# A change to a kernel

A Trainium2 kernel in raw Bass. Each change is traced through the code before it is run; then its result is given, and at the end why.

## The inputs

From the reference program:

~~~python
kernel_name = 'mk_pixart_resid_d2_seqx_r8_27b010'
~~~

The reference program's inputs, by name, type and shape:

~~~text
x: float32 [16, 128, 128]
ctx_1024: float32 [16, 128, 128]
condB_tau: float32 [16]
fside_BxS2_0: float32 [16, 128]
L0_xcond_Wq: float32 [128, 128]
L0_xcond_bq: float32 [128]
L0_xcond_Wk: float32 [128, 128]
L0_xcond_bk: float32 [128]
L0_xcond_Wv: float32 [128, 128]
L0_xcond_bv: float32 [128]
L0_xcond_Wo: float32 [128, 128]
L0_xcond_bo: float32 [128]
L0_ffn_Wg: float32 [128, 8]
L0_ffn_W1: float32 [8, 128, 512]
L0_ffn_b1: float32 [8, 512]
L0_ffn_W2: float32 [8, 512, 128]
L0_ffn_b2: float32 [8, 128]
L1_xcond_Wq: float32 [128, 128]
L1_xcond_bq: float32 [128]
L1_xcond_Wk: float32 [128, 128]
L1_xcond_bk: float32 [128]
L1_xcond_Wv: float32 [128, 128]
L1_xcond_bv: float32 [128]
L1_xcond_Wo: float32 [128, 128]
L1_xcond_bo: float32 [128]
L1_ffn_Wg: float32 [128, 8]
L1_ffn_bg: float32 [8]
L1_ffn_W1: float32 [8, 128, 512]
L1_ffn_b1: float32 [8, 512]
L1_ffn_W2: float32 [8, 512, 128]
L1_ffn_b2: float32 [8, 128]
~~~

## The kernel

This version passes the check below. Parts that the changes do not touch are left out, as marked.

~~~python
from contextlib import ExitStack
import numpy as np
import concourse.bass as bass
from concourse import mybir
F32 = mybir.dt.float32
F32R = mybir.dt.float32r
ALU = mybir.AluOpType
ACT = mybir.ActivationFunctionType
AX = mybir.AxisListType
P = 128
LAYERS = 2
BATCHES = 16
GROUP = 4
GROUPS = BATCHES // GROUP
GT = GROUP * P
TOKENS = BATCHES * P
HEADS = 16
HD = P // HEADS
HG = 4
HROWS = P // HG
UNITS = HG
EXPERTS = 8
FF = 512
FC = FF // P
# ... lines 25 to 29 left out
VW = 16
HW = 32
Y_BANKS = 2
ROW_ONE, ROW_MAX = 3 * HD, 3 * HD + 2
B1_ROWS = EXPERTS * FC
# ... lines 35 to 79 stand in the diff
for layer_, order_ in enumerate(ORDER):
    USES += [p for p in order_ if p[0] in MISC] + [("acc", layer_, g_) for g_ in range(GROUPS)]
MISC_USE = {piece: n for n, piece in enumerate(USES)}
def build(nc, x, ctx_in, tau, delta, wts, b1, bqk, bv, bo, wg, bg, w1, w2, b2, out):
    stack = ExitStack()
    with stack:
        def sb(name, shape, dt=F32):
            return stack.enter_context(nc.sbuf_tensor(name, shape, dt))
        def sem(name):
            return stack.enter_context(nc.semaphore(name))
        def f32(ap):
            return ap.bitcast(F32)
        X = sb("X", [P, BATCHES, P])
# ... lines 93 to 104 stand in the diff
        tau_sc = sb("tau_sc", [P, BATCHES])
        tau_raw = sb("tau_raw", [P, BATCHES])
# ... lines 107 to 113 stand in the diff
        bg_all = sb("bg_all", [P, EXPERTS])
        b2_sb = sb("b2_sb", [2 * EXPERTS, LAYERS, P])
        lower = sb("lower", [P, EXPERTS, EXPERTS])
        stats, mv = sb("stats", [P, GROUP, 6]), sb("mv", [P, GROUP, 2])
        var_eps, rstd = sb("var_eps", [P, GROUP]), sb("rstd", [P, GROUP])
        minus_half = sb("minus_half", [P, GROUP])
        xn = sb("xn", [P, GROUP, P])
# ... lines 121 to 150 stand in the diff
        bank = [stack.enter_context(nc.psum_tensor(f"bank{n}", [P, 512], F32)) for n in range(8)]
        a_bank, b_bank, pv_bank, misc_bank = bank[0:2], bank[2:4], bank[4], bank[5:8]
        h_bank, y_bank, gate_bank = bank[0:2], bank[2:4], bank[4]
        in_small, in_w = sem("in_small"), sem("in_w")
        in_x = [sem(f"in_x{g}") for g in range(GROUPS)]
        in_ctx = [sem(f"in_ctx{g}") for g in range(GROUPS)]
        in_rows, out_done = sem("in_rows"), sem("out_done")
        ident_ready = sem("ident_ready")
        const_ready = sem("const_ready")
        sel_ready = sem("sel_ready")
        delta_ready, extra_ready = sem("delta_ready"), sem("extra_ready")
        misc_full = sem("misc_full")
        misc_done = [sem(f"misc_done{n}") for n in range(MISC_BANKS)]
        hi_ready = sem("hi_ready")
        var_ready, rstd_ready = sem("var_ready"), sem("rstd_ready")
# ... lines 166 to 174 stand in the diff
        w1_ready, w2_ready = sem("w1_ready"), sem("w2_ready")
        h_full, h_free = sem("h_full"), sem("h_free")
        hh_ready, hl_ready, pl_ready = sem("hh_ready"), sem("hl_ready"), sem("pl_ready")
        y_full, y_free = sem("y_full"), sem("y_free")
        rows_ready = sem("rows_ready")
        gate_full, gate_free = sem("gate_full"), sem("gate_free")
        weighted_ready, acc_ready = sem("weighted_ready"), sem("acc_ready")
        def hidden_part(part, slot):
            return big[:, slot, part, :, :]
        def q_tile(g):
            return big[:, g % 2, 0, :, :]
        def k_tile(g):
            return big[:, g % 2, 1, :, :]
        def misc(piece):
            n = MISC_USE[piece]
            return misc_bank[n % MISC_BANKS], n
        def wait_full(eng, n):
            eng.wait_ge(misc_full, n + 1)
        def wait_done(eng, piece):
            n = MISC_USE[piece]
            eng.wait_ge(misc_done[n % MISC_BANKS], n // MISC_BANKS + 1)
        def done(n):
            return misc_done[n % MISC_BANKS]
        UPL = BATCHES * UNITS
# ... lines 199 to 202 left out
        def _(sp):
            for layer in range(LAYERS):
                for k in range(4):
                    sp.dma_start(w_raw[:, layer, k, :], wts[layer][k]).then_inc(in_w, 16)
            for layer in range(LAYERS):
                sp.dma_start(rows_raw[layer * B1_ROWS:(layer + 1) * B1_ROWS, :],
                             b1[layer].rearrange("e (c p) -> (e c) p", p=P)).then_inc(in_rows, 16)
                for k in range(2):
                    r = LAYERS * B1_ROWS + 2 * layer + k
                    sp.dma_start(rows_raw[r:r + 1, :], bqk[layer][k].rearrange("(a n) -> a n", a=1)).then_inc(in_rows, 16)
            for g in range(GROUPS):
                bs = slice(g * GROUP, (g + 1) * GROUP)
                sp.dma_start(X[:, bs, :], x[bs].rearrange("b t d -> t b d")).then_inc(in_x[g], 16)
                sp.dma_start(ctx_raw[:, bs, :], ctx_in[bs].rearrange("b t d -> t b d")).then_inc(in_ctx[g], 16)
            def load_expert(layer, e, slot):
                sp.dma_start(w1_raw[:, slot, :], w1[layer][e]).then_inc(w_load[slot], 16)
                sp.dma_start(w2_raw[:, slot, :, :], w2[layer][e].rearrange("(c p) d -> p c d", p=P)).then_inc(w_load[slot], 16)
            for slot in range(2):
                load_expert(0, slot, slot)
            sp.wait_ge(delta_ready, 2)
# ... lines 223 to 230 stand in the diff
                        sp.wait_ge(w2_ready, it * 2 + (first + slot + 1))
                        load_expert(layer, it * 2 + (2 + slot), slot)
                if layer + 1 < LAYERS:
                    for slot in range(2):
                        sp.wait_ge(w2_ready, first + EXPERTS - 2 + slot + 1)
                        load_expert(layer + 1, slot, slot)
            for g in range(GROUPS):
                wait_done(sp, ("acc", LAYERS - 1, g))
                bs = slice(g * GROUP, (g + 1) * GROUP)
                sp.dma_start(out[bs].rearrange("b t d -> t b d"), X[:, bs, :]).then_inc(out_done, 16)
            sp.wait_ge(out_done, 16 * GROUPS)
        @block.gpsimd
        def _(pool):
            pool.sem_inc(pl_ready, 1)
            pool.memset(ident[:, :], 0.0).then_inc(pool_step, 1)
            pool.wait_ge(pool_step, 1)
            pool.affine_select(out=ident[:, :], in_=ident[:, :], compare_op=ALU.not_equal, fill=1.0,
                               base=0, pattern=[[-1, P]], channel_multiplier=1).then_inc(ident_ready, 1)
            pool.memset(minus_half[:, :], -0.5).then_inc(const_ready, 1)
            pool.memset(lower[:, :, :], 1.0).then_inc(pool_step, 1)
            pool.wait_ge(pool_step, 2)
            pool.affine_select(out=lower[:, :, :], in_=lower[:, :, :], compare_op=ALU.is_gt, fill=0.0, base=0,
# ... lines 253 to 267 stand in the diff
                    if kind in ("ln1a", "ln2a"):
                        pool.wait_ge(var_ready, LN_INDEX[piece] + 1)
                        pool.tensor_tensor(rstd[:, :], var_eps[:, :], minus_half[:, :], ALU.pow).then_inc(rstd_ready, 1)
                    if kind == "ln1b":
                        pool.wait_ge(xn_ready, LN_INDEX[("ln1a", layer, g)] + 1)
                        if g == 0 and layer == 0:
                            pool.wait_ge(in_small, 16 * N_SMALL)
                        bs = slice(g * GROUP, (g + 1) * GROUP)
# ... lines 276 to 281 stand in the diff
                            split_weights(k, 0)
                    if kind in ("kp", "qp"):
                        k = int(kind == "qp")
                        n = SPLIT_INDEX[piece]
                        if n >= 2:
                            last = ("qs" if k else "ks", *SPLITS[n - 2][1:], HG - 1)
                            wait_full(pool, MISC_USE[last])
                        pool.wait_ge(part_hi_ready, n + 1)
                        pool.tensor_tensor(part_lo[:, k, :], full[:, k, :], f32(part_hi[:, k, :]),
                                           ALU.subtract).then_inc(part_lo_ready, 1)
# ... lines 292 to 298 stand in the diff
                        pool.wait_ge(hh_ready, it * (per * FC) + (layer * HPL + u * FC + c + 1))
                        pool.tensor_tensor(hidden_part(1, u % 2)[:, c, :], hidden[:, c % 2, :],
# ... lines 301 to 310 stand in the diff
                    for k, unit in enumerate(units):
                        if k < len(follow):
                            split_odd(*follow[k])
                        accumulate(*unit)
                        if k % GROUPS in (1, 2) and not (k >= GROUPS and last_pair and layer + 1 == LAYERS):
# ... lines 316 to 323 left out
        def _(pe):
            def claim(piece):
                b, n = misc(piece)
                if n >= MISC_BANKS:
                    pe.wait_ge(misc_done[n % MISC_BANKS], n // MISC_BANKS)
                return b
# ... lines 330 to 333 left out
            def tokens(b):
                return slice(b * P, (b + 1) * P)
            pe.wait_ge(ident_ready, 1)
            pe.wait_ge(in_w, 16 * 4 * LAYERS)
            for layer in range(LAYERS):
                dst = claim(("wT", layer))
                for k in range(4):
                    last = pe.transpose(dst[:, k * P:(k + 1) * P], w_raw[:, layer, k, :], ident[:, :])
# ... lines 342 to 345 left out
            for layer in range(LAYERS):
# ... lines 347 to 350 left out
                for piece in ORDER[layer]:
                    kind = piece[0]
                    g = b = piece[2]
                    grp = slice(g * GT, (g + 1) * GT)
                    if kind == "ctxT":
                        pe.wait_ge(in_ctx[g], 16)
                        dst = claim(piece)
                        for t in range(GROUP):
                            last = pe.transpose(dst[:, tokens(t)], ctx_raw[:, g * GROUP + t, :], ident[:, :])
                        last.then_inc(misc_full, 1)
                    elif kind in ("xT1", "xT2"):
                        pe.wait_ge(xn_ready, LN_INDEX[("ln" + kind[2] + "a", layer, g)] + 1)
                        dst = claim(piece)
                        for t in range(GROUP):
                            last = pe.transpose(dst[:, tokens(t)], xn[:, t, :], ident[:, :])
# ... lines 366 to 372 left out
                    elif kind == "qp":
                        wait_done(pe, ("xT1", layer, g))
                        dst = claim(piece)
                        product(dst[:, :], w_hi[:, layer, 0, :], w_lo[:, layer, 0, :],
                                xt_hi[:, grp], xt_lo[:, grp]).then_inc(misc_full, 1)
                    elif kind == "vp":
                        dst = claim(piece)
                        for t in range(GROUP):
                            at = tokens(g * GROUP + t)
                            last = product(dst[:, tokens(t)], ctx_hi[:, at], ctx_lo[:, at],
                                           w_hi[:, layer, 2, :], w_lo[:, layer, 2, :])
                        last.then_inc(misc_full, 1)
                    elif kind in ("qs", "ks"):
                        j = piece[3]
                        k = int(kind == "qs")
                        if j == 0:
                            pe.wait_ge(part_lo_ready, SPLIT_INDEX[("qp" if k else "kp", layer, g)] + 1)
                            pe.wait_ge(sel_ready, 1)
# ... lines 391 to 397 stand in the diff
                        grp_ = b // GROUP
# ... lines 399 to 418 stand in the diff
                        n = layer * UPL + b * UNITS + i
                        if i == 0:
                            wait_done(pe, ("mT", layer, b))
                        if n >= 2:
                            pe.wait_ge(b_free, n - 1)
                        rows = slice(HROWS * i, HROWS * (i + 1))
                        at = tokens(b % GROUP)
                        for j in range(HG):
                            last = pe.matmul(b_bank[n % 2][:, j * P:(j + 1) * P], k_tile(b // GROUP)[rows, j, at],
                                             q2[rows, b % 2, j, :], start=True, stop=True)
                        last.then_inc(b_full, 1)
                    elif kind == "PV":
# ... lines 431 to 433 left out
                        if i == 0:
                            if b % GROUP == 0:
                                wait_done(pe, ("vp", layer, b // GROUP))
                            pe.wait_ge(pv_free, layer * BATCHES + b)
                        for j in range(HG):
                            last = pe.matmul(pv_bank[HW * i:HW * i + VW, j * P:(j + 1) * P],
# ... lines 440 to 443 left out
                    elif kind == "pT":
                        pe.wait_ge(pv_free, layer * BATCHES + b + 1)
                        dst = claim(piece)
                        for j in range(HG):
                            last = pe.transpose(dst[:, j * P:(j + 1) * P], heads_t[:, j * P:(j + 1) * P], ident[:, :])
# ... lines 449 to 466 left out
                    elif kind == "gT":
                        pe.wait_ge(gates_ready, layer * GROUPS + g + 1)
                        dst = claim(piece)
                        for t in range(GROUP):
                            last = pe.transpose(dst[0:2 * EXPERTS, tokens(t)],
                                                gates[:, :, :, g * GROUP + t].rearrange("p k e -> p (k e)"), ident[:, :])
                        last.then_inc(misc_full, 1)
                    elif kind == "b2":
                        wait_done(pe, ("gT", layer, g))
                        dst = claim(piece)
                        for t in range(GROUP):
                            last = pe.matmul(dst[:, tokens(t)], f32(gates_t[:, tokens(g * GROUP + t)]), b2_sb[:, layer, :],
# ... lines 479 to 483 left out
                def hidden_chunk(it, slot, g, c):
# ... lines 485 to 489 left out
                    cs, ts = slice(c * P, (c + 1) * P), slice(g * GT, (g + 1) * GT)
                    product(dst, w1_hi[:, slot, cs], w1_lo[:, slot, cs], xt_hi[:, ts], xt_lo[:, ts]).then_inc(h_full, 1)
                def output_part(it, slot, g, c):
# ... lines 493 to 500 left out
                    hi, lo = hidden_part(0, u % 2)[:, c, :], hidden_part(1, u % 2)[:, c, :]
                    pe.matmul(dst, w2_hi[:, slot, c, :], hi, start=(c == 0), stop=False)
                    pe.matmul(dst, w2_lo[:, slot, c, :], hi, start=False, stop=False)
                    last = pe.matmul(dst, w2_hi[:, slot, c, :], lo, start=False, stop=(c == FC - 1))
                    if c == FC - 1:
                        last.then_inc(y_full, 1)
                def spread_gates(it, slot, g):
# ... lines 508 to 510 left out
                    pe.matmul(gate_bank[:, :], ones[:, :], gate_rows[:, u % 2, :],
                              start=True, stop=True).then_inc(gate_full, 1)
                def add_up(g):
                    piece = ("acc", layer, g)
# ... lines 515 to 521 stand in the diff
                    follow = units[1:] + ([] if last_pair else [(it + 1, 0, 0)])
                    for k, unit in enumerate(units):
                        spread_gates(*unit)
# ... lines 525 to 538 left out
        def _(act):
# ... lines 540 to 554 left out
            def hi_part(piece):
                src, n = misc(piece)
# ... lines 557 to 559 left out
            def split_weights(k, slot):
                raw, hi = ((w1_raw, w1_hi), (w2_raw, w2_hi))[k]
                src, dst = raw[:, slot], hi[:, slot]
                if k:
                    src, dst = (a.rearrange("p c d -> p (c d)") for a in (src, dst))
# ... lines 565 to 567 left out
            src, n = misc(("rT",))
            wait_full(act, n)
            act.activation(cols[:, 0:N_ROWS], src[:, 0:N_ROWS], ACT.Copy).then_inc(done(n), 1)
            for layer in range(LAYERS):
                for piece in ORDER[layer]:
# ... lines 573 to 580 left out
                    elif kind in ("kp", "qp"):
                        k = int(kind == "qp")
                        n = SPLIT_INDEX[piece]
                        if n >= 2:
# ... lines 585 to 590 stand in the diff
                        if piece[3] == 0:
                            act.wait_ge(sel_ready, 1)
                        act.activation(q_tile(g)[:, piece[3], :], src[:, :], ACT.Identity,
                                       bias=one_cols[:, 0:1]).then_inc(done(n), 1)
                    elif kind == "B":
                        i = piece[3]
                        n = layer * UPL + b * UNITS + i
                        act.wait_ge(b_full, n + 1)
                        if i == 0 and layer * BATCHES + b >= 2:
                            act.wait_ge(pv_full, layer * BATCHES + b - 1)
                        act.activation(probs[:, b % 2, i, :, :].rearrange("p j l -> p (j l)"), b_bank[n % 2][:, :],
                                       ACT.Exp).then_inc(b_free, 1)
                    elif kind == "PV" and piece[3] == UNITS - 1:
                        act.wait_ge(pv_full, layer * BATCHES + b + 1)
                        if layer * BATCHES + b >= 1:
                            lb = layer * BATCHES + b - 1
                            wait_full(act, MISC_USE[("pT", lb // BATCHES, lb % BATCHES)])
                        act.activation(heads_t[:, :], pv_bank[:, :], ACT.Copy).then_inc(pv_free, 1)
# ... lines 609 to 611 left out
                    elif kind == "gT":
                        src, n = misc(piece)
# ... lines 614 to 642 left out
        def _(dve):
            steps = [0]
            def chained(ins):
                steps[0] += 1
                ins.then_inc(dve_step, 1)
                dve.wait_ge(dve_step, steps[0])
# ... lines 649 to 651 left out
            split_target = {"wT": lambda p: (w_hi[:, p[1], :, :].rearrange("p k n -> p (k n)"), w_lo[:, p[1], :, :].rearrange("p k n -> p (k n)")),
                            "ctxT": lambda p: tuple(a[:, p[2] * GT:(p[2] + 1) * GT] for a in (ctx_hi, ctx_lo)),
                            "xT1": lambda p: tuple(a[:, p[2] * GT:(p[2] + 1) * GT] for a in (xt_hi, xt_lo)),
                            "xT2": lambda p: tuple(a[:, p[2] * GT:(p[2] + 1) * GT] for a in (xt_hi, xt_lo)),
                            "oT": lambda p: tuple(a[:, p[2] % 2, :] for a in (attn_hi, attn_lo))}
            def lo_part(piece):
                src, n = misc(piece)
                hi, lo = split_target[piece[0]](piece)
                hi_count[0] += 1
# ... lines 661 to 666 stand in the diff
                    dve.tensor_copy(sel[:, :, :].rearrange("p j (i r e) -> p j i r e", i=HG, e=HD)[:, :, :, r, :],
                                    heads)
            dve.memset(pv_bank[:, :], 0.0)
            by_row = ident[:, :].rearrange("p (i r) -> p r i", r=HROWS)
            for k, row in enumerate((ROW_ONE, ROW_MAX)):
                dve.tensor_reduce(one_cols[:, k:k + 1], by_row[:, row:row + 2, :], AX.XY, ALU.add)
            dve.tensor_reduce(own_rows[:, :], ident[0:2 * EXPERTS, 0:2 * EXPERTS].rearrange("p (k e) -> p e k", k=2),
                              AX.X, ALU.add)
            dve.wait_ge(in_small, 16 * N_SMALL)
            dve.tensor_copy(wg_hi[:, :, :], wg_raw[:, :, :])
            dve.tensor_scalar(tau_sc[:, :], tau_raw[:, :], SOFTMAX_SCALE, None, ALU.mult)
            chained(dve.tensor_scalar(delta_sc[:, :], delta_raw[:, :], SOFTMAX_SCALE, None, ALU.mult))
# ... lines 679 to 688 stand in the diff
                    kind = piece[0]
                    g = b = piece[2]
                    bs = slice(g * GROUP, (g + 1) * GROUP)
                    if kind in ("ln1a", "ln2a"):
                        if kind == "ln1a" and layer == 0:
                            dve.wait_ge(in_x[g], 16)
                        for t in range(GROUP):
                            ins = dve.bn_stats(stats[:, t, :], X[:, g * GROUP + t, :])
                        chained(ins)
                        for t in range(GROUP):
                            ins = dve.bn_aggr(mv[:, t, :], stats[:, t, :])
                        chained(ins)
                        dve.tensor_scalar(var_eps[:, :], mv[:, :, 1], LN_EPS, None, ALU.add).then_inc(var_ready, 1)
                    elif kind in ("ln1b", "ln2b"):
                        n = LN_INDEX[(kind[:3] + "a", layer, g)]
                        if n:
                            wait_full(dve, MISC_USE[("xT" + LNS[n - 1][0][2], *LNS[n - 1][1:])])
                        dve.wait_ge(rstd_ready, n + 1)
                        for t in range(GROUP):
                            ins = dve.tensor_scalar(xn[:, t, :], X[:, g * GROUP + t, :], mv[:, t, 0:1],
# ... lines 709 to 712 left out
                    elif kind in ("kp", "qp"):
                        k = int(kind == "qp")
                        src, n = misc(piece)
# ... lines 716 to 720 left out
                        if k:
                            ins = dve.scalar_tensor_tensor(
# ... lines 723 to 725 left out
                        else:
                            ins = dve.tensor_scalar(full[:, 0, :], src[:, :], cols[:, bias:bias + 1], None, ALU.add)
                        steps[0] += 1
                        ins.then_inc(dve_step, 1)
                        dve.wait_ge(dve_step, steps[0])
                        dve.sem_inc(full_ready, 1)
                        dve.sem_inc(done(n), 1)
                    elif kind == "vp":
                        src, n = misc(piece)
                        wait_full(dve, n)
                        for t in range(GROUP):
                            ins = dve.tensor_tensor(
# ... lines 738 to 750 stand in the diff
                        dve.wait_ge(a_full, n + 1)
                        dve.tensor_reduce(neg_max[:, b % 2, i * HG:(i + 1) * HG],
                                          a_bank[n % 2][:, :].rearrange("p (j s) -> p j s", s=P),
# ... lines 754 to 769 stand in the diff
                        pv = src[:, :].rearrange("p (h e) -> p h e", e=HW)
                        chained(dve.reciprocal(rec[:, :], pv[:, :, HD]))
                        dve.tensor_tensor(attn[:, :].rearrange("p (h e) -> p h e", e=HD), pv[:, :, 0:HD],
                                          rec[:, :].unsqueeze(2).broadcast_to([P, HEADS, HD]), ALU.mult)\
                            .then_inc(done(n), 1)
                    elif kind == "wo":
                        src, n = misc(piece)
# ... lines 777 to 779 left out
                        dve.tensor_tensor(X[:, b, :], src[:, 0:P], X[:, b, :], ALU.add).then_inc(done(n), 1)
                        if b % GROUP == GROUP - 1:
                            wait_done(dve, piece)
                    elif kind == "lg":
                        src, n = misc(piece)
                        wait_full(dve, n)
                        logit_src = src[:, 0:GROUP * EXPERTS].rearrange("p (b e) -> p b e", e=EXPERTS)
                        if layer == 1:
                            ins = dve.tensor_tensor(logits[:, :, :], logit_src,
                                                    bg_all[:, :].unsqueeze(1).broadcast_to([P, GROUP, EXPERTS]), ALU.add)
                        else:
# ... lines 791 to 811 stand in the diff
                            chained(dve.tensor_reduce(total, expd[:, :, :], AX.X, ALU.add))
                            chained(dve.reciprocal(rtotal, total))
                            chained(dve.tensor_tensor(shifted[:, :, :], expd[:, :, :], over_experts(rtotal), ALU.mult))
                            weight = shifted
                        else:
# ... lines 817 to 822 stand in the diff
                        chained(dve.tensor_tensor(gates_full[:, :, :], numer[:, :, :], over_experts(rpicked), ALU.mult))
                        g_hi, g_lo = (gates[:, k, :, bs].rearrange("p e b -> p b e") for k in range(2))
                        chained(dve.tensor_copy(g_hi.bitcast(F32R), gates_full[:, :, :]))
                        dve.tensor_tensor(g_lo, gates_full[:, :, :], g_hi, ALU.subtract).then_inc(gates_ready, 1)
                    elif kind == "b2":
                        src, n = misc(piece)
                        wait_full(dve, n)
                        dve.tensor_tensor(X[:, bs, :], src[:, :].rearrange("p (b d) -> p b d", d=P), X[:, bs, :],
                                          ALU.add).then_inc(done(n), 1)
                        wait_done(dve, piece)
                per = 2 * GROUPS
                def mask_rows(it, slot, g):
                    u = slot * GROUPS + g
                    dve.tensor_scalar(gate_rows[:, u % 2, :], f32(gates_t[:, g * GT:(g + 1) * GT]),
                                      own_rows[:, bass.ds(it * 2 + slot, 1)], None, ALU.mult).then_inc(rows_ready, 1)
# ... lines 838 to 847 left out
                def weigh_output(it, slot, g):
# ... lines 849 to 852 left out
                    dve.tensor_tensor(weighted[:, u % 2, :], y_bank[u % 2][:, :], gate_all[:, u % 2, :],
                                      ALU.mult).then_inc(y_free, 1)
# ... lines 855 to 866 left out
                def add_up(g):
                    piece = ("acc", layer, g)
                    src, n = misc(piece)
                    bs = slice(g * GROUP, (g + 1) * GROUP)
# ... lines 871 to 876 stand in the diff
                split_hidden(0, 0, 0)
                with dve.Fori(0, EXPERTS // 2 - 1) as it:
                    expert_pair(it, False)
                expert_pair(EXPERTS // 2 - 1, True)
                for g in range(GROUPS):
                    wait_done(dve, ("acc", layer, g))
LNS = [p for order in ORDER for p in order if p[0] in ("ln1a", "ln2a")]
LN_INDEX = {p: n for n, p in enumerate(LNS)}
# ... lines 885 to 891 stand in the diff
    nc = bacc.Bacc("TRN2", target_bir_lowering=False, num_devices=1)
    arrays, aps = {}, {}
# ... lines 894 to 908 left out
~~~

## The check

Each version is built for the chip and then run in the instruction-level simulator with its race detector on. The run must end, and the outputs must be finite and agree with the reference within bounds. A version can fail by a data race, a semaphore race, a deadlock, NaN or inf, wrong values, a read of memory that it has not written, or a refusal by the build. The simulator fills memory that was never written with NaN and refuses most reads of bytes that still belong to an earlier tile.

## Change 1, to the kernel above

~~~diff
--- before.py
+++ after.py
@@ -35,45 +35,37 @@
 MISC = ("wT", "rT", "ctxT", "xT1", "qp", "kp", "vp", "qs", "ks", "mT", "pT", "oT", "wo", "xT2", "lg", "gT",
         "b2", "acc")
 def attention_order(layer):
-    def piece(*names):
+    def piece(g, *names):
         return [(n, layer, g) if isinstance(n, str) else (n[0], layer, g, n[1]) for n in names]
-    g = 0
-    yield from piece("ln1a", "ln1b", *(["ctxT"] if layer == 0 else []), "xT1", "kp", "qp", "vp")
-    yield from piece(*[(k, j) for j in range(HG) for k in ("ks", "qs")])
-    for i in range(UNITS):
-        yield ("A", layer, 0, i)
-    g = 1
-    yield from piece("ln1a", "ln1b")
-    for s in range(BATCHES + 6):
+    yield from piece(0, "ln1a", "ln1b", *(["ctxT"] if layer == 0 else []), "xT1", "kp", "qp", "vp")
+    yield from piece(0, *[(k, j) for j in range(HG) for k in ("ks", "qs")])
+    grouped = [("ln1a", -6, 0), ("ln1b", -6, 2), ("xT1", -5, 1), ("kp", -5, 2), ("qp", -5, 3), ("vp", -3, 3)]
+    grouped += [((k, j), at, j) for j in range(HG) for k, at in (("ks", -4), ("qs", -3))]
+    grouped += [("ctxT", -5, 0)] if layer == 0 else []
+    done = [("ln2a", 6, 0), ("ln2b", 6, 2), ("xT2", 6, 3), ("lg", 7, 2), ("lg2", 8, 0), ("lg3", 8, 1), ("gT", 8, 3),
+            ("b2", 9, 1)]
+    for s in range(-2, BATCHES + 6):
         between = [[] for _ in range(UNITS)]
         if 2 <= s < BATCHES + 2:
             for i, name in ((0, "pT"), (2, "oT"), (3, "wo")):
                 between[i].append((name, layer, s - 2))
-        for name, at, i in (("ln2a", 6, 0), ("ln2b", 6, 2), ("xT2", 6, 3), ("lg", 7, 2), ("gT", 8, 1), ("b2", 9, 0)):
-            if s >= at and (s - at) % GROUP == 0 and (s - at) // GROUP < GROUPS:
-                between[i].append((name, layer, (s - at) // GROUP))
-        g, r = s // GROUP + 1, s % GROUP
-        if g < GROUPS:
-            parts = (((["ctxT"] if layer == 0 else []), ["xT1"], ["kp"], []),
-                     (["qp"], ["vp"], [("ks", 0)], [("ks", 1)]),
-                     ([("ks", 2)], [("ks", 3), ("qs", 0)], [("qs", 1), ("qs", 2)], [("qs", 3)]),
-                     ([], [], [], []))[r]
-            for i in range(UNITS):
-                between[i] += piece(*parts[i])
-        if g + 1 < GROUPS and r == 3:
-            between[0].append(("ln1a", layer, g + 1))
-            between[2].append(("ln1b", layer, g + 1))
+        for g in range(GROUPS):
+            for name, at, i in (grouped if g else []) + done:
+                if s == g * GROUP + at:
+                    between[i] += piece(g, name)
         if layer == 0 and s == 2:
             between[3].append(("w0", layer, 0))
         for i in range(UNITS):
-            if s + 1 < BATCHES:
-                yield ("A", layer, s + 1, i)
-            if s < BATCHES:
-                yield ("mT", layer, s) if i == 0 else ("B", layer, s, i - 1)
+            if s + 2 < BATCHES:
+                yield ("A", layer, s + 2, i)
+            if 0 <= s < BATCHES and i:
+                yield ("B", layer, s, i - 1)
+            if i == 2 and 0 <= s + 1 < BATCHES:
+                yield ("mT", layer, s + 1)
             if 1 <= s <= BATCHES:
                 yield ("PV", layer, s - 1, i)
             yield from between[i]
-        if s < BATCHES:
+        if 0 <= s < BATCHES:
             yield ("B", layer, s, UNITS - 1)
 ORDER = [list(attention_order(layer)) for layer in range(LAYERS)]
 USES = [("wT", layer) for layer in range(LAYERS)] + [("rT",)]
@@ -93,12 +85,12 @@
         ctx_raw = sb("ctx_raw", [P, BATCHES, P])
         ctx_hi, ctx_lo = sb("ctx_hi", [P, TOKENS], F32R), sb("ctx_lo", [P, TOKENS], F32R)
         xt_hi, xt_lo = sb("xt_hi", [P, TOKENS], F32R), sb("xt_lo", [P, TOKENS], F32R)
-        w_raw = sb("w_raw", [P, LAYERS, 4, P])
         w_hi, w_lo = sb("w_hi", [P, LAYERS, 4, P], F32R), sb("w_lo", [P, LAYERS, 4, P], F32R)
         rows_raw = sb("rows_raw", [P, P])
         cols = sb("cols", [P, P])
         N_ROWS = LAYERS * (B1_ROWS + 2)
         ident = sb("ident", [P, P])
+        ident_r = sb("ident_r", [P, P], F32R)
         one_cols = sb("one_cols", [P, 2])
         sel_q_hi, sel_q_lo = sb("sel_q_hi", [P, HG, P], F32R), sb("sel_q_lo", [P, HG, P], F32R)
         sel_k_hi, sel_k_lo = sb("sel_k_hi", [P, HG, P], F32R), sb("sel_k_lo", [P, HG, P], F32R)
@@ -107,7 +99,7 @@
         delta_raw = sb("delta_raw", [BATCHES, P])
         delta_sc = sb("delta_sc", [BATCHES, P])
         delta_hi, delta_lo = sb("delta_hi", [BATCHES, P], F32R), sb("delta_lo", [BATCHES, P])
-        k_extra = sb("k_extra", [P, TOKENS])
+        k_extra = sb("k_extra", [P, TOKENS], F32R)
         bv_all, bo_all = sb("bv_all", [P, LAYERS, P]), sb("bo_all", [P, LAYERS, P])
         wg_raw = sb("wg_raw", [P, LAYERS, EXPERTS])
         wg_hi, wg_lo = sb("wg_hi", [P, LAYERS, EXPERTS], F32R), sb("wg_lo", [P, LAYERS, EXPERTS], F32R)
@@ -121,30 +113,33 @@
         full = sb("full", [P, 2, GT])
         part_hi, part_lo = sb("part_hi", [P, 2, GT], F32R), sb("part_lo", [P, 2, GT], F32R)
         big = sb("big", [P, 2, 2, HG, GT], F32R)
+        k_apart = sb("k_apart", [P, 2, HG, HG, P], F32R)
         q2 = sb("q2", [P, 2, HG, P], F32R)
         probs = sb("probs", [P, 2, UNITS, HG, P])
+        w_raw = probs[:, 0:LAYERS, 0, :, :]
         v_sb = sb("v_sb", [P, 2, GROUP, HEADS, VW])
         heads_t = sb("heads_t", [P, HG * P])
         neg_max = sb("neg_max", [P, 2, HEADS])
-        max_cols = sb("max_cols", [P, HG, P])
+        max_cols = sb("max_cols", [P, HG, P], F32R)
         rec = sb("rec", [P, HEADS])
         attn = sb("attn", [P, P])
         attn_hi, attn_lo = sb("attn_hi", [P, 2, P], F32R), sb("attn_lo", [P, 2, P], F32R)
         logits, shifted = sb("logits", [P, GROUP, EXPERTS]), sb("shifted", [P, GROUP, EXPERTS])
         expd, numer = sb("expd", [P, GROUP, EXPERTS]), sb("numer", [P, GROUP, EXPERTS])
         gsmall = sb("gsmall", [P, 6, GROUP])
-        cmp_gt, cmp_eq = (sb(n, [P, GROUP, EXPERTS, EXPERTS]) for n in ("cmp_gt", "cmp_eq"))
+        cmp_ge, cmp_low, before = (sb(n, [P, GROUP, EXPERTS, EXPERTS]) for n in ("cmp_ge", "cmp_low", "before"))
         rank = sb("rank", [P, GROUP, EXPERTS])
         gates_full = sb("gates_full", [P, GROUP, EXPERTS])
         gates = sb("gates", [P, 2, EXPERTS, BATCHES])
-        gates_t = sb("gates_t", [2 * EXPERTS, TOKENS], F32R)
-        gate_rows = sb("gate_rows", [2 * EXPERTS, 2, GT], F32R)
+        gates_t = ctx_raw[0:2 * EXPERTS, :, :].rearrange("p b d -> p (b d)").bitcast(F32R)
+        gate_rows = q2[0:2 * EXPERTS, :, :, :].rearrange("p u j l -> p u (j l)")
         ones = sb("ones", [2 * EXPERTS, P], F32R)
         own_rows = sb("own_rows", [2 * EXPERTS, EXPERTS])
         hidden = probs[:, 0, 0:2, :, :].rearrange("p s j l -> p s (j l)")
         gate_all = probs[:, 1, 0:2, :, :].rearrange("p s j l -> p s (j l)")
         weighted = full
-        acc = ctx_raw[:, :, :].rearrange("p b d -> p (b d)")
+        def acc(g):
+            return probs[:, g // 2, 2 + g % 2, :, :].rearrange("p j l -> p (j l)")
         w1_raw, w2_raw = sb("w1_raw", [P, 2, FF]), sb("w2_raw", [P, 2, FC, P])
         w1_hi, w1_lo = sb("w1_hi", [P, 2, FF], F32R), sb("w1_lo", [P, 2, FF], F32R)
         w2_hi, w2_lo = sb("w2_hi", [P, 2, FC, P], F32R), sb("w2_lo", [P, 2, FC, P], F32R)
@@ -166,9 +161,11 @@
         xn_ready, bo_added = sem("xn_ready"), sem("bo_added")
         full_ready, part_hi_ready, part_lo_ready = sem("full_ready"), sem("part_hi_ready"), sem("part_lo_ready")
         a_full, a_free, b_full, b_free = sem("a_full"), sem("a_free"), sem("b_full"), sem("b_free")
+        k_apart_ready = [sem(f"k_apart_ready{n}") for n in range(2)]
         max_ready = sem("max_ready")
         pv_full, pv_free, attn_ready = sem("pv_full"), sem("pv_free"), sem("attn_ready")
         shifted_ready, exp_ready, gates_ready = sem("shifted_ready"), sem("exp_ready"), sem("gates_ready")
+        compared, before_ready = sem("compared"), sem("before_ready")
         dve_step, act_step, pool_step = sem("dve_step"), sem("act_step"), sem("pool_step")
         w_load = [sem(f"w_load{s}") for s in range(2)]
         w_hi_ready = sem("w_hi_ready")
@@ -223,8 +220,20 @@
             for i in range(HG):
                 for k, src in enumerate((f32(delta_hi[:, :]), delta_lo[:, :])):
                     r = HROWS * i + ROW_ONE + k
-                    sp.dma_start(k_extra[r:r + 1, :], src).then_inc(extra_ready, 16)
-            for layer in range(LAYERS):
+                    sp.dma_start(f32(k_extra[r:r + 1, :]), src).then_inc(extra_ready, 16)
+            for layer in range(LAYERS):
+                for b in range(BATCHES):
+                    n = layer * BATCHES + b
+                    if b % GROUP == 0:
+                        for j in range(HG):
+                            wait_done(sp, ("ks", layer, b // GROUP, j))
+                    if n >= 2:
+                        sp.wait_ge(a_full, (n - 1) * UNITS)
+                    at = slice((b % GROUP) * P, (b % GROUP + 1) * P)
+                    for i in range(HG):
+                        rows = slice(HROWS * i, HROWS * (i + 1))
+                        sp.dma_start(f32(k_apart[rows, n % 2, :, i, :]), f32(k_tile(b // GROUP)[rows, :, at]))\
+                          .then_inc(k_apart_ready[n % 2], 16)
                 first = layer * EXPERTS
                 with sp.Fori(0, EXPERTS // 2 - 1) as it:
                     for slot in range(2):
@@ -253,15 +262,21 @@
                                pattern=[[1, EXPERTS], [-1, EXPERTS]], channel_multiplier=0).then_inc(const_ready, 1)
             for sel in (sel_q_hi, sel_q_lo, sel_k_hi, sel_k_lo):
                 pool.memset(f32(sel[:, :, :]), 0.0).then_inc(const_ready, 1)
-            pool.memset(k_extra[:, :], 0.0).then_inc(const_ready, 1)
+            pool.memset(f32(k_extra[:, :]), 0.0).then_inc(const_ready, 1)
+            pool.memset(f32(k_apart[:, :, :, :, :]), 0.0).then_inc(const_ready, 1)
             pool.memset(v_sb[:, :, :, :, :], 0.0).then_inc(pool_step, 1)
             pool.wait_ge(pool_step, 3)
             pool.memset(v_sb[:, :, :, :, HD:HD + 1], 1.0).then_inc(const_ready, 1)
             pool.memset(f32(ones[:, :]), 1.0).then_inc(const_ready, 1)
-            pool.memset(max_cols[:, :, :], 0.0).then_inc(const_ready, 1)
+            pool.memset(f32(max_cols[:, :, :]), 0.0).then_inc(const_ready, 1)
             def split_weights(k, slot):
                 raw, hi, lo, ready = ((w1_raw, w1_hi, w1_lo, w1_ready), (w2_raw, w2_hi, w2_lo, w2_ready))[k]
                 pool.tensor_tensor(lo[:, slot], raw[:, slot], f32(hi[:, slot]), ALU.subtract).then_inc(ready, 1)
+            steps = [3]
+            def chained(ins):
+                steps[0] += 1
+                ins.then_inc(pool_step, 1)
+                pool.wait_ge(pool_step, steps[0])
             for layer in range(LAYERS):
                 for piece in ORDER[layer]:
                     kind, g = piece[0], piece[2]
@@ -276,6 +291,17 @@
                         pool.tensor_tensor(X[:, bs, :], X[:, bs, :],
                                            bo_all[:, layer, :].unsqueeze(1).broadcast_to([P, GROUP, P]),
                                            ALU.add).then_inc(bo_added, 1)
+                    if kind == "lg":
+                        pool.wait_ge(compared, layer * GROUPS + g + 1)
+                        for t in range(GROUP):
+                            ins = pool.tensor_tensor(cmp_low[:, t, :, :], cmp_ge[:, t, :, :], lower[:, :, :], ALU.mult)
+                        chained(ins)
+                        for t in range(GROUP):
+                            ins = pool.tensor_tensor(before[:, t, :, :], lower[:, :, :].rearrange("p a c -> p c a"),
+                                                     cmp_low[:, t, :, :].rearrange("p a c -> p c a"), ALU.subtract)
+                        chained(ins)
+                        pool.tensor_tensor(before[:, :, :, :], before[:, :, :, :], cmp_low[:, :, :, :],
+                                           ALU.add).then_inc(before_ready, 1)
                     if kind == "w0":
                         for k in range(2):
                             pool.wait_ge(w_hi_ready, k + 1)
@@ -292,7 +318,8 @@
                 pairs, per = EXPERTS // 2, 2 * GROUPS
                 if layer:
                     wait_full(pool, MISC_USE[("acc", layer - 1, GROUPS - 1)])
-                pool.memset(acc[:, :], 0.0).then_inc(acc_ready, 1)
+                pool.wait_ge(pv_full, (layer + 1) * BATCHES)
+                pool.memset(probs[:, :, 2:4, :, :], 0.0).then_inc(acc_ready, 1)
                 def split_odd(it, slot, g):
                     u = slot * GROUPS + g
                     for c in range(1, FC, 2):
@@ -301,10 +328,9 @@
                                            f32(hidden_part(0, u % 2)[:, c, :]), ALU.subtract).then_inc(pl_ready, 1)
                 def accumulate(it, slot, g):
                     u = slot * GROUPS + g
-                    ts = slice(g * GT, (g + 1) * GT)
                     pool.wait_ge(y_free, it * per + (layer * YPL + u + 1 + Y_BANKS))
                     pool.wait_ge(acc_ready, it * per + (layer * (YPL + 1) + u + 1))
-                    pool.tensor_tensor(acc[:, ts], acc[:, ts], weighted[:, u % 2, :], ALU.add).then_inc(acc_ready, 1)
+                    pool.tensor_tensor(acc(g), acc(g), weighted[:, u % 2, :], ALU.add).then_inc(acc_ready, 1)
                 def expert_pair(it, last_pair):
                     units = [(it, slot, g) for slot in range(2) for g in range(GROUPS)]
                     follow = units[1:] + ([] if last_pair else [(it + 1, 0, 0)])
@@ -391,7 +417,12 @@
                         dst = claim(piece)
                         hi, lo = (sel_q_hi, sel_q_lo) if k else (sel_k_hi, sel_k_lo)
                         pe.matmul(dst[:, :], hi[:, j, :], part_hi[:, k, :], start=True, stop=False)
-                        pe.matmul(dst[:, :], lo[:, j, :], part_lo[:, k, :], start=False, stop=True).then_inc(misc_full, 1)
+                        last = pe.matmul(dst[:, :], lo[:, j, :], part_lo[:, k, :], start=False, stop=bool(k))
+                        if not k:
+                            if layer == 0 and g == 0 and j == 0:
+                                pe.wait_ge(extra_ready, 16 * 2 * HG)
+                            last = pe.matmul(dst[:, :], ident_r[:, :], k_extra[:, grp], start=False, stop=True)
+                        last.then_inc(misc_full, 1)
                     elif kind == "A":
                         i = piece[3]
                         n = layer * UPL + b * UNITS + i
@@ -399,20 +430,22 @@
                         if b % GROUP == 0 and i == 0:
                             for j in range(HG):
                                 wait_done(pe, ("qs", layer, grp_, j))
-                                wait_done(pe, ("ks", layer, grp_, j))
                         if n >= 2:
                             pe.wait_ge(a_free, n - 1)
-                        rows = slice(HROWS * i, HROWS * (i + 1))
-                        at = tokens(b % GROUP)
+                        m = layer * BATCHES + b
+                        if i == 0:
+                            pe.wait_ge(k_apart_ready[m % 2], (m // 2 + 1) * 16 * HG)
+                        pe.matmul(a_bank[n % 2][:, :], q_tile(grp_)[:, i, tokens(b % GROUP)],
+                                  k_apart[:, m % 2, i, :, :].rearrange("p i s -> p (i s)"),
+                                  start=True, stop=True).then_inc(a_full, 1)
+                    elif kind == "mT":
+                        dst = claim(piece)
+                        pe.matmul(dst[:, :].rearrange("p (j l) -> p j l", l=P), ident_r[:, :],
+                                  q_tile(b // GROUP)[:, :, tokens(b % GROUP)], start=True, stop=False)
+                        pe.wait_ge(max_ready, layer * BATCHES + b + 1)
                         for j in range(HG):
-                            last = pe.matmul(a_bank[n % 2][:, j * P:(j + 1) * P], q_tile(grp_)[rows, j, at],
-                                             k_tile(grp_)[rows, j, at], start=True, stop=True)
-                        last.then_inc(a_full, 1)
-                    elif kind == "mT":
-                        pe.wait_ge(max_ready, layer * BATCHES + b + 1)
-                        dst = claim(piece)
-                        for j in range(HG):
-                            last = pe.transpose(dst[:, j * P:(j + 1) * P], max_cols[:, j, :], ident[:, :])
+                            last = pe.matmul(dst[:, j * P:(j + 1) * P], max_cols[:, j, :], ident_r[:, :],
+                                             start=False, stop=(j == HG - 1))
                         last.then_inc(misc_full, 1)
                     elif kind == "B":
                         i = piece[3]
@@ -515,7 +548,7 @@
                     pe.wait_ge(acc_ready, (layer + 1) * (YPL + 1) - GROUPS + g + 1)
                     dst = claim(piece)
                     for t in range(GROUP):
-                        last = pe.transpose(dst[:, tokens(t)], acc[:, tokens(g * GROUP + t)], ident[:, :])
+                        last = pe.transpose(dst[:, tokens(t)], acc(g)[:, tokens(t)], ident[:, :])
                     last.then_inc(misc_full, 1)
                 def expert_pair(it, last_pair):
                     units = [(it, slot, g) for slot in range(2) for g in range(GROUPS)]
@@ -585,6 +618,15 @@
                             wait_full(act, MISC_USE[("qs" if k else "ks", *SPLITS[n - 2][1:], HG - 1)])
                         act.wait_ge(full_ready, n + 1)
                         act.activation(part_hi[:, k, :], full[:, k, :], ACT.Copy).then_inc(part_hi_ready, 1)
+                    elif kind == "ks":
+                        src, n = misc(piece)
+                        wait_full(act, n)
+                        act.activation(k_tile(g)[:, piece[3], :], src[:, :], ACT.Copy).then_inc(done(n), 1)
+                    elif kind == "mT":
+                        src, n = misc(piece)
+                        wait_full(act, n)
+                        act.activation(q2[:, b % 2, :, :].rearrange("p j l -> p (j l)"), src[:, :],
+                                       ACT.Copy).then_inc(done(n), 1)
                     elif kind == "qs":
                         src, n = misc(piece)
                         wait_full(act, n)
@@ -661,6 +703,7 @@
                 dve.wait_ge(hi_ready, hi_count[0])
                 dve.tensor_tensor(lo, src[:, 0:hi.shape[1]], f32(hi), ALU.subtract).then_inc(done(n), 1)
             dve.wait_ge(const_ready, N_CONST)
+            dve.tensor_copy(ident_r[:, :], ident[:, :])
             heads = ident[:, :].rearrange("p (j i e) -> p j i e", j=HG, i=HG)
             for sel, octets in ((sel_q_hi, (0, 1)), (sel_q_lo, (2,)), (sel_k_hi, (0, 2)), (sel_k_lo, (1,))):
                 for r in octets:
@@ -679,10 +722,13 @@
             dve.tensor_tensor(wg_lo[:, :, :], wg_raw[:, :, :], f32(wg_hi[:, :, :]), ALU.subtract).then_inc(sel_ready, 1)
             chained(dve.tensor_copy(delta_hi[:, :], delta_sc[:, :]))
             dve.tensor_tensor(delta_lo[:, :], delta_sc[:, :], f32(delta_hi[:, :]), ALU.subtract).then_inc(delta_ready, 1)
-            dve.tensor_scalar(k_extra[:, :], k_extra[:, :], one_cols[:, 1:2], None, ALU.add).then_inc(delta_ready, 1)
+            dve.tensor_scalar(k_extra[:, :], f32(k_extra[:, :]), one_cols[:, 1:2], None, ALU.add).then_inc(delta_ready, 1)
             for layer in range(LAYERS):
                 lo_part(("wT", layer))
             wait_done(dve, ("rT",))
+            top, total, rtotal, picked, guarded, rpicked = (gsmall[:, k, :] for k in range(6))
+            def over_experts(a):
+                return a.unsqueeze(2).broadcast_to([P, GROUP, EXPERTS])
             by_head = max_cols[:, :, :].rearrange("p j (i r) -> p i j r", r=HROWS)
             for layer in range(LAYERS):
                 for piece in ORDER[layer]:
@@ -738,13 +784,6 @@
                                 v_sb[:, g % 2, t, :, 0:HD], src[:, t * P:(t + 1) * P].rearrange("p (h e) -> p h e", e=HD),
                                 bv_all[:, layer, :].rearrange("p (h e) -> p h e", e=HD), ALU.add)
                         ins.then_inc(done(n), 1)
-                    elif kind == "ks":
-                        src, n = misc(piece)
-                        wait_full(dve, n)
-                        if layer == 0 and g == 0:
-                            dve.wait_ge(extra_ready, 16 * 2 * HG)
-                        dve.tensor_tensor(k_tile(g)[:, piece[3], :], src[:, :], k_extra[:, g * GT:(g + 1) * GT],
-                                          ALU.add).then_inc(done(n), 1)
                     elif kind == "A":
                         i = piece[3]
                         n = layer * UPL + b * UNITS + i
@@ -754,16 +793,13 @@
                                           AX.X, ALU.max, negate=True).then_inc(a_free, 1)
                         if i == UNITS - 1:
                             dve.wait_ge(a_free, n + 1)
-                            m = neg_max[:, b % 2, :].rearrange("p (i j) -> p i j", j=HG)
-                            chained(dve.tensor_copy(by_head[:, :, :, ROW_MAX].bitcast(F32R), m))
-                            dve.tensor_tensor(by_head[:, :, :, ROW_MAX + 1], m, by_head[:, :, :, ROW_MAX],
+                            m = neg_max[:, b % 2, :].rearrange("p (j i) -> p i j", j=HG)
+                            if layer or b:
+                                lb = layer * BATCHES + b - 1
+                                wait_full(dve, MISC_USE[("mT", lb // BATCHES, lb % BATCHES)])
+                            chained(dve.tensor_copy(by_head[:, :, :, ROW_MAX], m))
+                            dve.tensor_tensor(by_head[:, :, :, ROW_MAX + 1], m, f32(by_head[:, :, :, ROW_MAX]),
                                               ALU.subtract).then_inc(max_ready, 1)
-                    elif kind == "mT":
-                        src, n = misc(piece)
-                        wait_full(dve, n)
-                        at = slice((b % GROUP) * P, (b % GROUP + 1) * P)
-                        dve.tensor_tensor(q2[:, b % 2, :, :], src[:, :].rearrange("p (j l) -> p j l", l=P),
-                                          f32(q_tile(b // GROUP)[:, :, at]), ALU.add).then_inc(done(n), 1)
                     elif kind == "pT":
                         src, n = misc(piece)
                         wait_full(dve, n)
@@ -791,21 +827,16 @@
                             ins = dve.tensor_copy(logits[:, :, :], logit_src)
                         ins.then_inc(done(n), 1)
                         wait_done(dve, piece)
-                        top, total, rtotal, picked, guarded, rpicked = (gsmall[:, k, :] for k in range(6))
-                        def over_experts(a):
-                            return a.unsqueeze(2).broadcast_to([P, GROUP, EXPERTS])
                         chained(dve.tensor_reduce(top, logits[:, :, :], AX.X, ALU.max))
                         dve.tensor_tensor(shifted[:, :, :], logits[:, :, :], over_experts(top), ALU.subtract)\
                            .then_inc(shifted_ready, 1)
-                        other = logits[:, :, :].unsqueeze(2).broadcast_to([P, GROUP, EXPERTS, EXPERTS])
-                        own = logits[:, :, :].unsqueeze(3).broadcast_to([P, GROUP, EXPERTS, EXPERTS])
-                        dve.tensor_tensor(cmp_gt[:, :, :, :], other, own, ALU.is_gt)
-                        chained(dve.tensor_tensor(cmp_eq[:, :, :, :], other, own, ALU.is_equal))
-                        low = lower[:, :, :].rearrange("p a c -> p (a c)").unsqueeze(1).broadcast_to([P, GROUP, EXPERTS * EXPERTS])
-                        flat = "p b a c -> p b (a c)"
-                        chained(dve.tensor_tensor(cmp_eq[:, :, :, :].rearrange(flat), cmp_eq[:, :, :, :].rearrange(flat), low, ALU.mult))
-                        chained(dve.tensor_tensor(cmp_gt[:, :, :, :], cmp_gt[:, :, :, :], cmp_eq[:, :, :, :], ALU.add))
-                        dve.tensor_reduce(rank[:, :, :], cmp_gt[:, :, :, :], AX.X, ALU.add)
+                        dve.tensor_tensor(cmp_ge[:, :, :, :],
+                                          logits[:, :, :].unsqueeze(2).broadcast_to([P, GROUP, EXPERTS, EXPERTS]),
+                                          logits[:, :, :].unsqueeze(3).broadcast_to([P, GROUP, EXPERTS, EXPERTS]),
+                                          ALU.is_ge).then_inc(compared, 1)
+                    elif kind == "lg2":
+                        dve.wait_ge(before_ready, layer * GROUPS + g + 1)
+                        dve.tensor_reduce(rank[:, :, :], before[:, :, :, :], AX.X, ALU.add)
                         dve.wait_ge(exp_ready, layer * GROUPS + g + 1)
                         weight = expd
                         if layer == 1:
@@ -817,6 +848,7 @@
                             chained(dve.tensor_copy(total, top))
                         chained(dve.scalar_tensor_tensor(out=numer[:, :, :], in0=rank[:, :, :], scalar=1.5,
                                                          in1=weight[:, :, :], op0=ALU.is_lt, op1=ALU.mult))
+                    elif kind == "lg3":
                         chained(dve.tensor_reduce(picked, numer[:, :, :], AX.X, ALU.add))
                         chained(dve.tensor_scalar(guarded, picked, GATE_EPS, None, ALU.max))
                         chained(dve.reciprocal(rpicked, guarded))
@@ -871,6 +903,7 @@
                     wait_full(dve, n)
                     dve.tensor_tensor(X[:, bs, :], src[:, :].rearrange("p (b d) -> p b d", d=P), X[:, bs, :],
                                       ALU.add).then_inc(done(n), 1)
+                dve.wait_ge(b_full, (layer + 1) * UPL)
                 for g in range(GROUPS):
                     wait_done(dve, ("gT", layer, g))
                 mask_rows(0, 0, 0)
@@ -885,7 +918,7 @@
 SPLITS = [p for order in ORDER for p in order if p[0] in ("kp", "qp")]
 SPLIT_INDEX = {p: n for n, p in enumerate(SPLITS)}
 N_SMALL = 2 + 5 * LAYERS + 1
-N_CONST = 10
+N_CONST = 11
 def kernel(**inputs):
     import concourse.bacc as bacc
     from concourse.bass_utils import run_bass_kernel_spmd
~~~

### Trace

**Step 1. The hunks in order.**
- `attention_order`: `piece` takes g. New tables `grouped` and `done` carry offsets. s starts at -2, A runs two batches ahead, mT one ahead, and kinds `lg2` and `lg3` appear.
- Buffers: `ident_r` and `k_apart` are new. `w_raw` and `acc(g)` become views of `probs`, `gates_t` a view of `ctx_raw`, `gate_rows` a view of `q2`. `k_extra` and `max_cols` become F32R, and `cmp_ge`, `cmp_low`, `before` replace two compare tiles.
- Semaphores: `k_apart_ready[2]`, `compared`, `before_ready`.
- SP: four DMAs per batch into `k_apart`.
- Pool: the `k_apart` memset, the rank work at `lg`, and the `probs` memset behind `pv_full`.
- PE: ks adds `k_extra` in PSUM, A is one K=128 matmul, mT adds q in PSUM, acc transposes use `acc(g)`.
- ACT: takes ks and mT evacuation.
- DVE: `ident_r` copy, new `neg_max` order, a wait before `max_cols`, lg split in three, a `b_full` wait before `mask_rows`. `N_CONST` becomes 11.

**Step 2. N_CONST.** The increments are minus_half 1, lower 1, sels 4, k_extra 1, k_apart 1, v_sb 1, ones 1, max_cols 1. The sum is 11, which matches.

**Step 3. k_apart.** Batch n waits `a_full >= (n-1)*UNITS`. For n=2 that is 4, so batch 0's A units have read slot 0. For n=31 it is 120, covering batches 0..29. Each batch adds 4*16=64, and PE waits `(m // 2 + 1) * 16 * HG`: 64 for m=0 and 1, 128 for m=2, 1024 for m=31. Is the memset ordered before the first DMA? SP waits for ks, ks waits `sel_ready`, and DVE gives that after `const_ready` 11. Can ACT overwrite `k_tile` under a DMA? ks(g+2) is at s=4g+4, while PE awaited the last batch of g at s=4g+1 and its last B is at s=4g+3. The order holds.

**Step 4. A and neg_max layout.** Unit j multiplies q plane j by `k_apart[:, slot, j, i, :]`, which is nonzero only on rows of block i. Column block i is therefore head (i, j), stored at j*4+i, and `"p (j i) -> p i j"` reads it so. Off-block rows are zeros from the memset, and the shapes are [128,128] by [128,512], one bank.

**Step 5. mT.** The q matmul with start=True covers all 512 columns, then four start=False matmuls add the transposed `max_cols`, so no bits are cleared between. mT(b) sits at s=b-1, slot 2. `max_ready` for b comes from A(b,3) at s=b-2. DVE's new wait before writing batch b asks for mT(b-1), at s=b-2 slot 2, ahead of A(b,3) in slot 3. There is no cycle. ACT writes `q2[b%2]` only after PE has passed B(b-2).

**Step 6. Aliases.** `w_raw` is read by the first PE transposes, and ACT's exp writes follow `b_full` from later matmuls. The Trainium skill's TensorE page says that matmuls complete in program order, so this closes. `gates_t` of group g lies over `ctx_raw` of group g, whose ctxT is at s=4g-5 against gT at 4g+8. `gate_rows` over `q2` is closed by `dve.wait_ge(b_full, (layer + 1) * UPL)`. The `probs` memset is closed by `pv_full >= (layer+1)*16`. The `gates_t` evacuation on ACT is in left-out lines.

**Step 7. Rank.** `before` becomes lower^T - (lower*ge)^T + lower*ge, which counts greater experts and ties below. Pool waits `compared`, and DVE lg2 waits `before_ready`. The Pool steps are separated by `chained`.

**Step 8. The layernorm schedule.** `stats`, `mv`, `var_eps` and `rstd` have one buffer each. Does each "a" piece still meet its "b" piece before the next "a"? The entries are ("ln1a", -6, 0), ("ln1b", -6, 2), ("ln2a", 6, 0), ("ln2b", 6, 2). For g=1,2,3, ln1a falls at s=-2, 2, 6. For g=0..3, ln2a falls at s=6, 10, 14, 18. At s=6 both ln2a(0) and ln1a(3) match. The loop goes over g upward, so slot 0 holds ln2a(0), ln1a(3) and slot 2 holds ln2b(0), ln1b(3). Formerly ln1a was at r==3 and ln2a at s ≡ 2 mod 4, with no shared step.

**Step 9. Running s=6, layer 0.** In LNS, ln1a(0..3) and ln2a(0) give ln2a(0) index 3 and... the sequence is ln1a(0)=0, ln1a(1)=1, ln1a(2)=2, ln2a(0)=3, ln1a(3)=4. DVE at ln2a(0) writes `var_eps` and raises `var_ready` to 4. Pool waits for 4, then reads `var_eps` in `pool.tensor_tensor(rstd..., var_eps..., minus_half..., ALU.pow)`. DVE goes straight to ln1a(3): bn_stats, chained, bn_aggr into `mv`, chained, then `dve.tensor_scalar(var_eps[:, :], ...)`. The only waits are on `dve_step` (the `in_x` one is for data), none on `rstd_ready`. Pool's read of `var_eps` for index 3 and this write are unordered.

A second pair follows. `var_ready` 5 lets Pool write `rstd` for index 4. DVE's ln2b(0) waits only `rstd_ready >= 4` and reads `rstd`, while Pool may be writing it. ln2b(0) also reads `mv` that now holds group 3's means, which makes group 0's values wrong in any order.

**Step 10. Could this be a deadlock first?** ln1b(3) waits for xT2(0), which PE issues in slot 3. PE needs A(8,3) with A(8,1) reduced (DVE slot 1), wo(4) with oT(4) split (before ln2b in slot 2), mT(7) evacuated by ACT, and `xn_ready` 4 from ln2b(0). None needs DVE past ln1b(3). The run goes on.

**Step 11. Remaining places.** The SBUF change is +16 KiB for k_apart, +0.5 ident_r, +1 compares, -4 w_raw, -8 gates_t, -4 gate_rows, about +1.5 KiB. The total is not formed here. The DMAs use f32 on both sides, so no cast arises on SP. `delta_lo` enters an F32R matmul unrounded; whether the builder objects, the Trainium skill does not say.

**Step 12. Weighing.** The collision at s=6 is fixed by the order itself. It brings unordered accesses to `var_eps` and `rstd` between DVE and Pool, and wrong means through `mv`. The race detector meets the accesses while the run is still in layer 0, before any output is compared. The forecast is a data race, with wrong values as the runner-up.

Verdict before the run: it fails with a data race (chance of passing: 4 in 100).

### Result

The version failed with a data race.

~~~text
RaceCondition: Single-core race (core 0)
WRITE(var_eps) without proper synchronization with prior op READ(var_eps) which is Pool instruction #35, but this WRITE is only synchronized with Pool instructions through #34.
Prior Instruction I-409 :  PL TensorTensor wait:S[var_ready]>=4 out=[dt.float32@rstd_set:[[4, 128], [1, 4]]] in=[dt.float32@var_eps_set:[[4, 128], [1, 4]], dt.float32@minus_half_set:[[4, 128], [1, 4]]] op=AluOpType.pow  update:S[rstd_ready]++1
Current Instruction I-7683 : DVE TensorScalarPtr wait:S[dve_step]>=31 out=[dt.float32@var_eps_set:[[4, 128], [1, 4]]] in=[dt.float32@mv_set+1:[[8, 128], [2, 4]], 0.00001] op0=AluOpType.add reverse0=False op1=AluOpType.bypass reverse1=False apply_transpose=False is_tensor_scalar_addr=False is_scalar_tensor_tensor=False is_tensor_tensor_scan=False negate_second_output=False  update:S[var_ready]++1
~~~

## Trying a fix

Steps 8 and 9 found this fault. Pool #35 is I-409, the pow waiting `var_ready` 4 and reading `var_eps`; DVE I-7683, waiting `dve_step` 31, overwrites it, ordered only through #34. The `grouped` entries of "ln1a" and "ln1b" must give separate pairs, which also protects `rstd` and `mv`.

~~~diff
--- before.py
+++ after.py
@@ -40,5 +40,5 @@
     yield from piece(0, "ln1a", "ln1b", *(["ctxT"] if layer == 0 else []), "xT1", "kp", "qp", "vp")
     yield from piece(0, *[(k, j) for j in range(HG) for k in ("ks", "qs")])
-    grouped = [("ln1a", -6, 0), ("ln1b", -6, 2), ("xT1", -5, 1), ("kp", -5, 2), ("qp", -5, 3), ("vp", -3, 3)]
+    grouped = [("ln1a", -6, 3), ("ln1b", -5, 0), ("xT1", -5, 1), ("kp", -5, 2), ("qp", -5, 3), ("vp", -3, 3)]
     grouped += [((k, j), at, j) for j in range(HG) for k, at in (("ks", -4), ("qs", -3))]
     grouped += [("ctxT", -5, 0)] if layer == 0 else []
~~~

At s=6 the order becomes ln2a(0), ln2b(0), xT2(0), ln1a(3), with ln1b(3) at s=7 slot 0, still before xT1(3) in slot 1. ln2b(0) waits for `rstd_ready` 4 before the next write of `var_eps`. LN_INDEX keeps its order, and the wait for xT2(0) refers to an earlier piece, so no cycle appears. Semaphore counts and space are unchanged. The main risk is a later fault in layer 0's expert phase or layer 1 that the race hid. Chance of passing: 77 in 100.

The patched version passed the check.

The pass confirms that the moved pair removes the race, and that the rest of the change runs to the end with values within bounds; the patched version was not run on a chip. It cures the fault by piece order, with no wait added. It gives up slack: ln1b now stands one slot before xT1 instead of three. The hidden later fault that the forecast feared did not appear.

## Why change 1 failed

The rule comes from the code: `dve.wait_ge(rstd_ready, n + 1)` in the "b" piece orders DVE behind Pool's read, so each "b" must precede the next "a". The first kernel kept this through its order: ln1a at s % 4 == 3, ln2a at s % 4 == 2, each "b" in the step of its "a".

A chip would be harmed (not run): by DVE program order, ln1a(3) replaces `mv` before ln2b(0) reads it.

The trace in hindsight. The trace's forecast was right, and steps 8 and 9 decided it. Step 9's further faults, the `rstd` overlap and the overwritten `mv`, are real in the code though the message does not reach them. The patched version has neither, since ln2b(0) in slot 2 of s = 6 precedes ln1a(3) in slot 3. Step 6 left the `gates_t` evacuation to left-out lines; the pass found no fault there. Step 11 left open the space total and whether the builder accepts unrounded `delta_lo`; the build went through, so both are settled for the builder. Step 10's argument against a deadlock concerns the failing order, whose run stopped at the race, so it stays untested.

To carry over. When a change re-times pieces that share single-buffered scratch, list the steps at which each family's writer and reader fall. Check that no second writer comes between a writer and the piece holding the wait that releases the buffer.
